# A change to a kernel

A Trainium2 kernel in raw Bass. Each change is traced through the code before it is run; then its result is given, and at the end why.

## The inputs

The reference program's inputs, by name, type and shape:

~~~text
L0_attn_x: float32 [4, 256, 256]
L0_attn_Wq: float32 [256, 256]
L0_attn_Wkv_down: float32 [64, 256]
L0_attn_Wk_up: float32 [256, 64]
L0_attn_Wv_up: float32 [256, 64]
L0_attn_Wo: float32 [256, 256]
L0_ffn_w_fc: float32 [1024, 256]
L0_ffn_w_proj: float32 [256, 1024]
~~~

## The kernel

This version passes the check below. Parts that the changes do not touch are left out, as marked.

~~~python
import concourse.bass as bass
from concourse import mybir
from contextlib import ExitStack
B, T, C, L, H, F = 4, 256, 256, 64, 16, 1024
HD = C // H
P = 128
WINDOW, SINK = 64, 4
TT_ = T // P
CC = C // P
FC = F // P
G = 4
NT = H // G
# ... lines 13 to 21 left out
def layer_kernel(nc, x, wq, wkv, wku, wvu, wo, wfc, wproj, c_idf, c_idh, c_idb, c_mask0, c_mask1,
                 c_msink, c_bias, c_mov, c_rowlo, c_gmask, c_vsmask, c_vsones, out):
    fp32, fp32r = mybir.dt.float32, mybir.dt.float32r
    bf16, fp16 = mybir.dt.bfloat16, mybir.dt.float16
# ... lines 26 to 29 left out
    with ctx:
        def sb(name, shape, dt):
            return ctx.enter_context(nc.sbuf_tensor(name, shape, dt))
        def sem(name):
            return ctx.enter_context(nc.semaphore(name))
# ... lines 35 to 52 left out
        wfc_r = sb("wfc_r", [P, FC, C], fp32)
# ... lines 54 to 59 left out
        neg_t = sb("neg_t", [P, 2, FC * C], fp16)
        tern = sb("tern", [P, 2, FC * C], fp16)
        fcT = sb("fcT", [P, CC, F], fp16)
        prT = sb("prT", [P, FC, C], fp16)
        wsum = sb("wsum", [P, 2, FC], fp32)
# ... lines 65 to 75 left out
        un = sb("un", [P, 2], fp32)
# ... lines 77 to 117 left out
        E32 = sb("E32", [P, 4, 2, 2 * T], fp32)
        EH = sb("EH", [P, G, NT, T], fp16)
        EL = sb("EL", [P, G, NT, T], fp16)
        ES32 = sb("ES32", [H * SINK, T], fp32)
        ESH = sb("ESH", [H * SINK, T], fp16)
        ESL = sb("ESL", [H * SINK, T], fp16)
        rden = sb("rden", [P, TT_, H], fp32)
        y = sb("y", [P, TT_, C], fp32)
        yhT = sb("yhT", [P, CC, T], fp16)
# ... lines 127 to 134 stand in the diff
        mvh = sb("mvh", [P, TT_, 2], fp32)
        veh = sb("veh", [P, TT_], fp32)
        rsh = sb("rsh", [P, TT_], fp32)
        ch = sb("ch", [P, TT_, F], fp32)
        t2s = sb("t2s", [P, TT_, F], fp32)
        gh = sb("gh", [P, TT_], fp32)
        ghr = sb("ghr", [P, TT_], fp32)
        ga2 = sb("ga2", [P, TT_], fp32)
        a2 = sb("a2", [P, TT_], fp32)
        t2h = sb("t2h", [P, TT_, FC, P], fp16)
        t2l = sb("t2l", [P, TT_, FC, P], fp16)
        ring = [ctx.enter_context(nc.psum_tensor(f"ring{i}", [P, 2, 512], fp32)) for i in range(3)]
        aux = ctx.enter_context(nc.psum_tensor("aux", [P, 512], fp32))
        acc = ctx.enter_context(nc.psum_tensor("acc", [P, 512], fp32))
        ps_wq, ps_wku, ps_wvu = ring[0][:, 0, :], ring[0][0:L, 1, 0:C], ring[0][0:L, 1, C:2 * C]
        ps_wkv, ps_wo = ring[1][:, 0, 0:CC * L], ring[1][:, 1, :]
# ... lines 151 to 157 left out
        ld_x = stage("ld_x", 16); ld_res = stage("ld_res", 16); st_out = primed_stage("st_out", 16)
# ... lines 159 to 162 left out
        w_tr = sem("w_tr"); w_ev = sem("w_ev"); w_sq = sem("w_sq"); w_lo = sem("w_lo"); w_thr = sem("w_thr"); w_neg = sem("w_neg"); w_sqtot = sem("w_sqtot"); bounds = sem("bounds"); roots = sem("roots"); scales = sem("scales"); undo = sem("undo"); w_abs = sem("w_abs"); w_tot = sem("w_tot"); w_tern = sem("w_tern")
# ... lines 164 to 174 left out
        s1 = stage("s1", 6); red1 = stage("red1", 6); red1s = stage("red1s", 1)
        mm_ok = stage("mm_ok", 1); m_ok = stage("m_ok", 2); mT = stage("mT", 1); mT_ok = stage("mT_ok", 1)
        s2 = stage("s2", 4); s2s = primed_stage("s2s", 1); ex = primed_stage("ex", 4); exh = stage("exh", 4); el_ok = primed_stage("el_ok", 4); exs = stage("exs", 2); els = stage("els", 1)
        pv = primed_stage("pv", TT_); y_ok = stage("y_ok", TT_); tr_y = primed_stage("tr_y", 1)
        yh_ok = stage("yh_ok", 1); yl_ok = stage("yl_ok", 1); mm_wo = primed_stage("mm_wo", 1)
        fc = stage("fc", TT_); gelu = primed_stage("gelu", TT_); ch_ok = stage("ch_ok", TT_); t2 = primed_stage("t2", TT_); gh_ok = stage("gh_ok", TT_)
        tr_h = stage("tr_h", TT_); t2h_ok = stage("t2h_ok", TT_); t2l_ok = primed_stage("t2l_ok", TT_)
        pr = primed_stage("pr", TT_); a2_ok = primed_stage("a2_ok", TT_); pool_b = stage("pool_b", 6)
        att_ok = primed_stage("att_ok", 1); ffn_ok = primed_stage("ffn_ok", TT_); xa_ok = primed_stage("xa_ok", 1); o_ok = primed_stage("o_ok", 1)
        DF, DB = 7, 10
        dve_f = stage("dve_f", DF); dve_b = stage("dve_b", DB)
        def wait(eng, st, b, k=None):
            s, per, start = st
            v = b * per + (per if k is None else k) + start
            if not isinstance(v, int) or v > start:
                eng.wait_ge(s, v)
        def wait_before(eng, st, b):
            wait(eng, st, b, 0)
# ... lines 193 to 198 left out
        USES = (
            [("fc", i, [(gelu, i + 1)]) for i in range(TT_)]
            + [("f_tr", 0, [(xl_ok, 1), (tl_ok, 1)])]
            + [("p2", r, [(exh, r + 1)]) for r in range(4)]
            + [("f_q", 0, [(q_ok, 1)]), ("f_k", 0, [(kl_ok, 1)])]
            + [("t2T", i, [(t2l_ok, i + 1)]) for i in range(TT_)]
            + [("f_v", 0, [(v_ok, 1), (vs_ok, 1)])]
            + [("f_p1", r, [(red1, r + 1)] + ([(red1s, 1)] if r == 5 else [])) for r in range(6)]
# ... lines 207 to 209 left out
        AT = {(n, i): u for u, (n, i, _) in enumerate(USES)}
        def take(eng, name, i, b, back, front):
            u = AT[(name, i)]
            v, cur = u, True
            while True:
# ... lines 215 to 221 left out
                if cur and not (front if is_front else back):
                    continue
                if not cur and not is_front and not back:
                    continue
                if not cur and is_front and not back:
                    break
                for st, k in USES[v][2]:
                    if cur:
                        wait(eng, st, b + 1 if is_front else b, k)
                    elif is_front:
                        wait(eng, st, b, k)
                    else:
# ... lines 234 to 239 stand in the diff
            with eng.Fori(0, B - 2) as b:
                body(b, True, True, True)
            body(B - 2, True, True, False)
            body(B - 1, True, False, False)
        block = ctx.enter_context(nc.Block())
        @block.sync
        def _(sp):
            sp.dma_start(idf[:], c_idf).then_inc(ld_id, 16)
            sp.dma_start(xin[:], x_v[0]).then_inc(ld_x[0], 16)
# ... lines 249 to 252 left out
            for dst, src in ((rowlo, c_rowlo), (gmask, c_gmask), (vsmask, c_vsmask), (idh, c_idh), (VSH, c_vsones),
                             (idb, c_idb), (mask0, c_mask0), (mask1, c_mask1), (msink, c_msink), (mov, c_mov),
                             (bias, c_bias)):
                view = dst[:].bitcast(mybir.dt.uint16) if dst.dtype == bf16 else dst[:]
                sp.dma_start(view, src).then_inc(ld_const, 16)
            def body(b, back, front, rows):
                if back:
                    wait_before(sp, xa_ok, b)
                    sp.dma_start(xres[:], x_v[b]).then_inc(ld_res[0], 16)
                    wait(sp, o_ok, b)
                    sp.dma_start(out_v[b], ob[:]).then_inc(st_out[0], 16)
            schedule(sp, body)
            wait(sp, st_out, B - 1)
        @block.gpsimd
        def _(pool):
            for n, (dst, v) in enumerate(((neghalf, -0.5), (wsq, 0.0), (ones, 1.0), (BDH, 0.0), (BDL, 0.0),
                                          (VH, 1.0), (VL, 0.0), (VSL, 0.0))):
                nc.gpsimd.memset(dst[:], v).then_inc(memsets, 1)
# ... lines 271 to 273 left out
            def norms():
# ... lines 275 to 277 left out
                nc.gpsimd.tensor_tensor(root[:], sq[:], rsq[:], ALU.mult).then_inc(roots, 1)
            def low_half(b, r):
                gp, tp = divmod(r, 2)
                wait(pool, ex, b, r + 1)
                wait(pool, exh, b, r + 1)
# ... lines 283 to 287 left out
            def body(b, back, front, rows):
# ... lines 289 to 292 left out
                if rows:
                    wait_apart(pool, var1, n)
                    nc.gpsimd.tensor_scalar(ve1[:], mv1[:, :, 1], LN_EPS, None, ALU.add).then_inc(pool_f[0], 1)
# ... lines 296 to 302 left out
                if front:
# ... lines 304 to 308 left out
                    nc.gpsimd.tensor_scalar(a1[:], ga1[:], gam128[:, 0:1], None, ALU.mult).then_inc(a1_ok[0], 1)
# ... lines 310 to 312 left out
                if back:
                    for i in range(TT_):
                        wait_apart(pool, gh_ok, b, i + 1)
                        nc.gpsimd.tensor_scalar(veh[:, i:i + 1], mvh[:, i, 1:2], FFN_EPS, None, ALU.add).then_inc(pool_b[0], 1)
# ... lines 317 to 319 left out
                        nc.gpsimd.tensor_tensor(ga2[:, i:i + 1], rsh[:, i:i + 1], gh[:, i:i + 1], ALU.mult).then_inc(pool_b[0], 1)
                        if i == 0:
                            wait_before(pool, ffn_ok, b)
                        wait_apart(pool, pool_b, b, 3 * i + 3)
                        nc.gpsimd.tensor_scalar(a2[:, i:i + 1], ga2[:, i:i + 1], gam128[:, 1:2], None, ALU.mult).then_inc(a2_ok[0], 1)
                if rows:
                    if not (back or front):
                        norms()
                    wait_apart(pool, gx_ok, n)
                    nc.gpsimd.tensor_scalar(ve2[:], mv2[:, :, 1], FFN_EPS, None, ALU.add).then_inc(pool_f[0], 1)
# ... lines 330 to 332 left out
                    if front:
                        wait(pool, a1_ok, n - 1)
                    nc.gpsimd.tensor_tensor(ga1[:], rs2[:], gx[:], ALU.mult).then_inc(pool_f[0], 1)
                if front:
                    if back:
                        wait(pool, pv, b)
                    wait_apart(pool, vs_ok, f, 1)
                    nc.gpsimd.tensor_copy(VSH[:, :, 0:HD], vs32[:]).then_inc(vs_ok[0], 1)
                    wait(pool, vs_ok, f, 2)
# ... lines 342 to 353 stand in the diff
            act.dma_start(wq_r[:], wq.rearrange("(c p) k -> p c k", p=P)).then_inc(ld_w[0], 16)
            act.dma_start(wkv_r[:], wkv).then_inc(ld_w[1], 16)
            act.dma_start(wvu_r[:], wvu.rearrange("(c p) k -> p c k", p=P)).then_inc(ld_w[3], 16)
            for n, w in enumerate((wq_r, wkv_r, wku_r, wvu_r, wo_r)):
                act.wait_ge(ld_w[n], 16)
                if n == 0:
                    act.wait_ge(memsets, N_SET)
                rows = w.shape[0]
# ... lines 362 to 367 left out
            nc.scalar.activation(wkvT[:, 0], ps_wkv.rearrange("p (c l) -> p c l", c=CC), ACT.Copy, scale=sc[:, 1:2]).then_inc(w_ev, 1)
            for c in range(CC):
                nc.scalar.activation(wqT[:, 0, c, :, :, :], ps_wq[:, c * C:(c + 1) * C].rearrange("p (h e) -> p h e", h=H).unsqueeze(2).to_broadcast([P, H, 2, HD]),
                                     ACT.Copy, scale=sc[:, 0:1]).then_inc(w_ev, 1)
            act.wait_ge(w_tr, 3)
            nc.scalar.activation(woT[:, 0], ps_wo.rearrange("p (c k) -> p c k", c=CC), ACT.Copy, scale=sc[:, 4:5]).then_inc(w_ev, 1)
            def up_weights():
                nc.scalar.activation(wkT[:, 0], ps_wku.rearrange("p (h e) -> p h e", h=H).unsqueeze(2).to_broadcast([L, H, 2, HD]),
                                     ACT.Copy, scale=sc[0:L, 2:3]).then_inc(w_ev, 1)
                nc.scalar.activation(wvT[:, 0], ps_wvu, ACT.Copy, scale=sc[0:L, 3:4]).then_inc(w_ev, 1)
            def body(b, back, front, rows):
                f = b + 1
                def exponentials(r):
                    gp, tp = divmod(r, 2)
                    at = (slice(None), slice(2 * gp, 2 * gp + 2), slice(2 * tp, 2 * tp + 2))
                    src = ring[AT[("p2", r)] % 3]
# ... lines 384 to 386 left out
                    nc.scalar.activation(E32[:, r], src[:], ACT.Exp, scale=un[:, 0:1]).then_inc(ex[0], 1)
                    nc.scalar.activation(EH[at].rearrange("p g t q -> p g (t q)"), src[:], ACT.Exp, scale=un[:, 0:1]).then_inc(exh[0], 1)
# ... lines 389 to 391 left out
                if back:
                    for i in range(TT_):
# ... lines 394 to 397 left out
                        nc.scalar.activation(gl[:, i, :], ring[AT[("fc", i)] % 3][:].rearrange("p a n -> p (a n)"),
                                             ACT.Gelu, scale=a1[:, i:i + 1]).then_inc(gelu[0], 1)
                if front:
                    wait(act, tr_x, f)
                    src = ring[AT[("f_tr", 0)] % 3]
                    if back:
                        wait(act, mm_q, b)
                    nc.scalar.activation(xhT[:], src[:, 0, :].rearrange("p (c t) -> p c t", c=CC), ACT.Copy).then_inc(xh_ok[0], 1)
                    if back:
                        wait(act, fc, b)
                    nc.scalar.activation(thT[:], src[:, 1, :].rearrange("p (c t) -> p c t", c=CC), ACT.Copy).then_inc(th_ok[0], 1)
                    if not back:
                        up_weights()
                if back:
                    wait(act, s2s, b)
                    wait_before(act, pv, b)
                    for e in (ES32, ESH):
                        nc.scalar.activation(e[:], aux[0:H * SINK, 0:T], ACT.Exp, scale=un[0:H * SINK, 0:1]).then_inc(exs[0], 1)
# ... lines 416 to 419 left out
                if front:
# ... lines 421 to 423 left out
                    nc.scalar.activation(latH[:], aux[0:L, 0:T], ACT.Copy).then_inc(lath_ok[0], 1)
                    nc.scalar.activation(latSH[:], aux[0:L, 0:SINK].unsqueeze(1).to_broadcast([L, H, SINK]),
                                         ACT.Copy).then_inc(lath_ok[0], 1)
# ... lines 427 to 430 left out
                if front:
                    wait(act, mm_q, f)
                    if back:
                        wait(act, q_ok, b)
                    nc.scalar.activation(qh[:], ring[AT[("f_q", 0)] % 3][:].rearrange("p a n -> p (a n)"), ACT.Copy).then_inc(qh_ok[0], 1)
                    wait(act, mm_k, f)
                    if back:
                        wait(act, s2s, b)
                    nc.scalar.activation(KH[:].rearrange("p t n -> p (t n)"), ring[AT[("f_k", 0)] % 3][:].rearrange("p a n -> p (a n)"),
                                         ACT.Copy, scale=KV_SCALE).then_inc(kh_ok[0], 1)
                def hidden_high(i):
# ... lines 442 to 448 stand in the diff
                if back and rows:
                    wait(act, nmx_ok, b + 2)
                    for i in range(TT_):
                        nc.scalar.activation(cx[:, i, :], xn[:, i, :], ACT.Identity, bias=nmx[:, i:i + 1]).then_inc(cx_ok[0], 1)
                if back:
                    hidden_high(1)
                if front:
                    wait(act, mm_v, f)
                    if back:
                        wait(act, pv, b)
                    else:
                        act.wait_ge(memsets, N_SET)
                    slot = ring[AT[("f_v", 0)] % 3]
                    nc.scalar.activation(VH[:, :, :, 0:HD], slot[:].rearrange("p a n -> p (a n)")[:, 0:3 * C]
# ... lines 463 to 469 stand in the diff
                def ffn_scaled(i):
# ... lines 471 to 491 stand in the diff
                for c in range(FC):
                    nc.scalar.activation(tern[:, 0, c * C:(c + 1) * C], wfc_r[:, c, :], ACT.Abs,
                                         accum_out=wsum[:, 0, c:c + 1]).then_inc(w_abs, 1)
            def weights_transposed():
# ... lines 496 to 504 stand in the diff
        def _(dve):
            def flat(t):
                return t.rearrange("p a n -> p (a n)")
            pro = [0]
            def did_pro(ins):
                pro[0] += 1
                ins.then_inc(dve_pro, 1)
            def settle_pro():
                dve.wait_ge(dve_pro, pro[0])
            def squared_norms():
                dve.wait_ge(w_sqtot, 1)
                nc.vector.tensor_scalar(sq[:], acc[:, 0:10].rearrange("p (a c) -> p a c", a=5)[:, :, 0], LEAST, None, ALU.max).then_inc(bounds, 1)
            def scale_factors():
                dve.wait_ge(roots, 1)
                nc.vector.tensor_scalar(sc[:], rsq[:], NORM, None, ALU.mult).then_inc(scales, 1)
                did_pro(nc.vector.tensor_scalar(rr[:, 0:1], root[:, 0:1], root[:, 2:3], 1.0 / (NORM ** 2 * HD ** 0.5), ALU.mult, ALU.mult))
                did_pro(nc.vector.tensor_scalar(rr[:, 1:2], root[:, 4:5], root[:, 3:4], NORM ** -2, ALU.mult, ALU.mult))
                settle_pro()
                nc.vector.tensor_scalar(un[:], rr[:], root[:, 1:2], 1.0 / (NORM * KV_SCALE), ALU.mult, ALU.mult).then_inc(undo, 1)
            def weight_low_halves(up):
                def low(ev, k, lo, src, hi):
                    dve.wait_ge(w_ev, ev)
                    nc.vector.scalar_tensor_tensor(out=lo, in0=src, scalar=sc[0:src.shape[0], k:k + 1], in1=hi,
                                                   op0=ALU.mult, op1=ALU.subtract).then_inc(w_lo, 1)
# ... lines 529 to 538 left out
            def weights():
                dve.wait_ge(w_tot, 1)
                did_pro(nc.vector.tensor_reduce(out=gam[:], in_=acc[:, 0:2 * FC].rearrange("p (a c) -> p a c", a=2), axis=AX.X, op=ALU.add))
                settle_pro()
                nc.vector.tensor_scalar(gam128[:], gam[:], 1.0 / (F * C * QB), None, ALU.mult).then_inc(means, 1)
                did_pro(nc.vector.tensor_scalar(thr[:], gam[:], 1.0 / (F * C), FFN_EPS, ALU.mult, ALU.add))
                settle_pro()
                nc.vector.tensor_scalar(nthr[:], thr[:], -0.5, None, ALU.mult).then_inc(w_thr, 1)
                nc.vector.tensor_scalar(thr[:], thr[:], 0.5, None, ALU.mult).then_inc(w_thr, 1)
            def weight_sums():
                dve.wait_ge(ld_wp, 16)
                nc.vector.tensor_reduce(out=wsum[:, 1, :], in_=flat(wpr_r).rearrange("p (a k) -> p a k", k=C), axis=AX.X, op=ALU.add,
# ... lines 551 to 561 left out
            def body(b, back, front, rows):
# ... lines 563 to 569 left out
                def maxima(r):
                    wait(dve, s1, f, r + 1)
                    src = ring[AT[("f_p1", r)] % 3]
                    if r < 2:
                        nc.vector.tensor_reduce(out=mx[:, 0, 8 * r:8 * r + 8], in_=src[:].rearrange("p a (t k) -> p (a t) k", t=NT),
                                                axis=AX.X, op=ALU.max).then_inc(red1[0], 1)
                    else:
                        gp, tp = divmod(r - 2, 2)
                        o = mx[:, 1, :].rearrange("p (g t) -> p g t", g=G)[:, 2 * gp:2 * gp + 2, 2 * tp:2 * tp + 2]
                        nc.vector.tensor_reduce(out=o, in_=src[:, :, 0:2 * (T - BLK)].rearrange("p a (t k) -> p a t k", t=2),
                                                axis=AX.X, op=ALU.max).then_inc(red1[0], 1)
# ... lines 581 to 588 left out
                def row_norm():
                    wait(dve, rstd1, n)
                    wait(dve, var1, n)
                    if front:
                        wait(dve, tr_x, b + 1)
                    for i in range(TT_):
                        nc.vector.tensor_scalar(xn[:, i, :], xin[:, i, :], mv1[:, i, 0:1], rs1[:, i:i + 1],
                                                ALU.subtract, ALU.mult).then_inc(xn_ok[0], 1)
# ... lines 597 to 603 left out
                    nc.vector.tensor_scalar(nmx[:], mv2[:, :, 0], -1.0, None, ALU.mult).then_inc(nmx_ok[0], 1)
                def row_scale():
# ... lines 606 to 611 left out
                    if front:
# ... lines 613 to 619 left out
                    nc.vector.tensor_scalar(gxq[:], gxr[:], QB, None, ALU.mult).then_inc(gxq_ok[0], 1)
                    if not back:
                        wait(dve, gxq_ok, n)
                        for i in range(TT_):
                            nc.vector.tensor_scalar(txs[:, i, :], cx[:, i, :], gxq[:, i:i + 1], None, ALU.mult).then_inc(tx_ok[0], 1)
                if back:
                    wait(dve, mT, b)
                    wait_before(dve, s2s, b)
                    nc.vector.tensor_copy(mov[BLK:BLK + 2 * H, :], aux[BLK:BLK + 2 * H, 0:T // 2].bitcast(bf16)).then_inc(mT_ok[0], 1)
                if not (back or front):
# ... lines 630 to 643 left out
                def hidden_scaled(i):
                    wait(dve, ch_ok, b, i + 1)
                    if i == 0:
                        wait_before(dve, a2_ok, b)
                    nc.vector.tensor_reduce(out=gh[:, i:i + 1], in_=ch[:, i, :], axis=AX.X, op=ALU.max,
                                            apply_absolute_value=True).then_inc(gh_ok[0], 1)
                    wait(dve, gh_ok, b, i + 1)
                    did(nc.vector.reciprocal(ghr[:, i:i + 1], gh[:, i:i + 1]), "b")
                    settle("b")
# ... lines 653 to 659 stand in the diff
                if front:
                    wait(dve, tr_x, f)
                    src = ring[AT[("f_tr", 0)] % 3]
                    wait(dve, xh_ok, f)
                    nc.vector.tensor_tensor(xlT[:], src[:, 0, :].rearrange("p (c t) -> p c t", c=CC), xhT[:], ALU.subtract).then_inc(xl_ok[0], 1)
                    wait(dve, th_ok, f)
                    nc.vector.tensor_tensor(tlT[:], src[:, 1, :].rearrange("p (c t) -> p c t", c=CC), thT[:], ALU.subtract).then_inc(tl_ok[0], 1)
                if front and not back:
                    weight_low_halves(up=True)
                if back:
                    hidden_scaled(0)
                if rows and (front or back):
                    row_stats()
                if front and not back:
# ... lines 674 to 678 left out
                if front:
                    wait(dve, mm_lat, f)
                    wait(dve, lath_ok, f)
                    nc.vector.tensor_tensor(latL[:], aux[0:L, 0:T], latH[:], ALU.subtract).then_inc(latl_ok[0], 1)
                    nc.vector.tensor_tensor(latSL[:], aux[0:L, 0:SINK].unsqueeze(1).to_broadcast([L, H, SINK]), latSH[:], ALU.subtract).then_inc(latl_ok[0], 1)
                if rows and (front or back):
                    row_norm()
                if front and not back:
                    weights()
                if front:
# ... lines 689 to 692 left out
                    nc.vector.scalar_tensor_tensor(out=flat(Q), in0=qh[:], scalar=rowlo[:, 0:1],
                                                   in1=ring[AT[("f_q", 0)] % 3][:].rearrange("p a n -> p (a n)"),
                                                   op0=ALU.mult, op1=ALU.add).then_inc(q_ok[0], 1)
                    wait(dve, kh_ok, f)
                    nc.vector.scalar_tensor_tensor(out=flat(KL), in0=ring[AT[("f_k", 0)] % 3][:].rearrange("p a n -> p (a n)"), scalar=KV_SCALE,
                                                   in1=flat(KH), op0=ALU.mult, op1=ALU.subtract).then_inc(kl_ok[0], 1)
                    wait(dve, kl_ok, f)
                    for d, s in ((BDH, KH), (BDL, KL)):
                        o = flat(d).rearrange("p (t n) -> p t n", t=NT)
                        o = bass.AP(o.tensor, o.offset, [o.ap[0], [P + SINK, NT], [NT * SINK, G], [1, SINK]])
                        nc.vector.tensor_tensor(o, s[:, :, 0:SINK].unsqueeze(2).to_broadcast([P, NT, G, SINK]),
                                                gmask[:].unsqueeze(1).unsqueeze(3).to_broadcast([P, NT, G, SINK]), ALU.mult).then_inc(bd_ok[0], 1)
                    if not back:
# ... lines 706 to 711 stand in the diff
                        o = (acc if i == 0 else aux)[:, 0:H * VW].rearrange("p (h d) -> p h d", h=H)
                        did(nc.vector.reciprocal(rden[:, i, :], o[:, :, HD]), "b")
                        settle("b")
                        if i == 0:
# ... lines 716 to 722 stand in the diff
                    nc.vector.scalar_tensor_tensor(out=VL[:, :, :, 0:HD], in0=ring[AT[("f_v", 0)] % 3][:].rearrange("p a n -> p (a n)")[:, 0:3 * C]
                                                   .rearrange("p (j h d) -> p j h d", j=3, h=H), scalar=KV_SCALE, in1=VH[:, :, :, 0:HD],
                                                   op0=ALU.mult, op1=ALU.subtract).then_inc(v_ok[0], 1)
                    wait(dve, mm_v, f)
                    nc.vector.scalar_tensor_tensor(out=vs32[:], in0=ring[AT[("f_v", 0)] % 3][0:H * SINK, 1, C:2 * C].rearrange("p (h d) -> p h d", h=H), scalar=KV_SCALE,
                                                   in1=vsmask[:].unsqueeze(2).to_broadcast([H * SINK, H, HD]), op0=ALU.mult, op1=ALU.mult).then_inc(vs_ok[0], 1)
                if back:
                    wait(dve, yh_ok, b)
                    wait_before(dve, mm_wo, b)
                    nc.vector.tensor_tensor(ylT[:], aux[:].rearrange("p (c t) -> p c t", c=CC), yhT[:], ALU.subtract).then_inc(yl_ok[0], 1)
                if rows and back:
                    row_scale()
                if front:
# ... lines 736 to 739 left out
                if front:
                    for r in range(3, 6):
                        maxima(r)
                    nc.vector.tensor_reduce(out=flat(smx), in_=ring[AT[("f_p1", 5)] % 3][:, 0, 512 - TT_ * H * SINK:512].rearrange("p (h s) -> p h s", s=SINK),
                                            axis=AX.X, op=ALU.max).then_inc(red1s[0], 1)
                    wait(dve, red1, f)
                    wait(dve, red1s, f)
                    nc.vector.tensor_tensor(flat(mm), flat(mx), flat(smx), ALU.max).then_inc(mm_ok[0], 1)
                    wait(dve, mm_ok, f)
                    if back:
                        wait(dve, mT, b)
                    nc.vector.tensor_scalar(mhl[:, :, 0, :], mm[:], -1.0, None, ALU.mult).then_inc(m_ok[0], 1)
# ... lines 752 to 757 stand in the diff
                assert not back or steps["b"] == DB, steps
            schedule(dve, body)
        @block.tensor
        def _(pe):
            def flat(t):
                return t.rearrange("p a n -> p (a n)")
            pe.wait_ge(ld_id, 16)
            pe.wait_ge(ld_w[0], 16)
            for c in range(CC):
# ... lines 767 to 772 left out
            for n, (w, dst) in enumerate(((wku_r, ps_wku), (wvu_r, ps_wvu))):
                pe.wait_ge(ld_w[2 + n], 16)
                for r in range(CC):
                    last = nc.tensor.transpose(dst[:, r * P:(r + 1) * P], w[:, r, :], idf[:])
# ... lines 777 to 783 left out
            nc.tensor.matmul(acc[:, 0:10], ones[:], flat(wsq), start=True, stop=True).then_inc(w_sqtot, 1)
            N_EV, N_LO = 6, 9
            HALVES = ((0, 0), (0, 1), (1, 0))
            def weight_totals():
                pe.wait_ge(w_abs, FC + 1)
                pe.wait_ge(bounds, 1)
                nc.tensor.matmul(acc[:, 0:2 * FC], ones[:], flat(wsum), start=True, stop=True).then_inc(w_tot, 1)
            def first_ternary():
                pe.wait_ge(w_tern, 1)
                pe.wait_ge(means, 1)
                wait(pe, latl_ok, 0)
                for c, dst in enumerate((acc[:], aux[:])):
                    for k in range(FC):
                        last = nc.tensor.transpose(dst.bitcast(fp16)[:, k * P:(k + 1) * P],
# ... lines 798 to 809 stand in the diff
            def body(b, back, front, rows):
                f = b + 1
                def slot(name, i=0):
                    return take(pe, name, i, b, back, front)
                def fc_tile(i):
                    if i == 0:
                        wait(pe, th_ok, b); wait(pe, tl_ok, b)
                    s = slot("fc", i)
                    for n in range(2):
                        for m, (c, src) in enumerate([(c, src) for src in (thT, tlT) for c in range(CC)]):
                            last = nc.tensor.matmul(s[:, n, :], src[:, c, i * P:(i + 1) * P], fcT[:, c, 512 * n:512 * n + 512],
                                                    start=(m == 0), stop=(m == 2 * CC - 1))
                    last.then_inc(fc[0], 1)
                def sink_scores(o):
                    wait(pe, bd_ok, f)
                    nc.tensor.matmul(o[:, 0:H * SINK], idb[:], msink[:], start=True, stop=False, skip_group_check=True)
                    for i in range(TT_):
                        for t in range(NT):
                            last = nc.tensor.matmul(o[:, i * H * SINK:(i + 1) * H * SINK], Q[:, t, i * P:(i + 1) * P], BDH[:, t, 0:H * SINK],
                                                    start=False, stop=(t == NT - 1), skip_group_check=True)
                    return last
                def window_scores(r):
# ... lines 832 to 836 left out
                    s = slot("f_p1", r)
                    q0, k0, heads, mask = (0, 0, range(NT), mask0) if r < 2 else (P, BLK, range(2 * (r % 2), 2 * (r % 2) + 2), mask1)
                    n, gp = mask.shape[1], (r if r < 2 else (r - 2) // 2)
                    for a in range(2):
                        nc.tensor.matmul(s[:, a, 0:n * len(heads)].rearrange("p (t k) -> p t k", t=len(heads)), idb[:],
                                         mask[:].unsqueeze(1).to_broadcast([P, len(heads), n]), start=True, stop=False, skip_group_check=True)
                    for j, t in enumerate(heads):
                        for a in range(2):
                            g = 32 * (2 * gp + a)
                            last = nc.tensor.matmul(s[:, a, n * j:n * j + n], Q[g:g + 32, t, q0:q0 + P], KH[g:g + 32, t, k0:k0 + n],
                                                    start=False, stop=True, skip_group_check=True)
# ... lines 848 to 850 left out
                def transposed_rows():
                    s = slot("f_tr")
# ... lines 853 to 861 left out
                def latents():
# ... lines 863 to 868 left out
                    for n, (x_half, w_half) in enumerate(HALVES):
                        for c in range(CC):
                            last = nc.tensor.matmul(aux[0:L, 0:T], wkvT[:, w_half, c, :], (xhT, xlT)[x_half][:, c, :],
                                                    start=(n == 0 and c == 0), stop=(n == 2 and c == CC - 1))
                    last.then_inc(mm_lat[0], 1)
                if back:
# ... lines 875 to 877 left out
                    for i in range(TT_):
                        last = nc.tensor.transpose(aux[BLK:BLK + 2 * H, 0:T // 2].bitcast(bf16)[:, i * P:(i + 1) * P],
# ... lines 880 to 882 left out
                    if front:
                        transposed_rows()
                    wait(pe, mT_ok, b); wait(pe, kl_ok, b)
                    nc.tensor.matmul(aux[:, 0:T], bias[:, 2 * H, :], mov[:], start=True, stop=False, skip_group_check=True)
                    for t in range(NT):
                        for K in (BDH, BDL):
                            last = nc.tensor.matmul(aux[:, 0:T], K[:, t, :], Q[:, t, :], start=False,
                                                    stop=(t == NT - 1 and K is BDL), skip_group_check=True)
                    last.then_inc(s2s[0], 1)
                    for r in range(4):
                        gp, tp = divmod(r, 2)
                        s = slot("p2", r)
                        for j in range(2):
                            for a in range(2):
                                hm = NT * (2 * gp + a) + 2 * tp + j
                                nc.tensor.matmul(s[:, a, T * j:T * j + BLK], bias[:, hm, :], mov[:, 0:BLK],
                                                 start=(j == 0), stop=False, skip_group_check=True)
                                nc.tensor.matmul(s[:, a, T * j + BLK:T * j + T], bias[:, H + hm, :], mov[:, BLK:T],
                                                 start=False, stop=False, skip_group_check=True)
                        for j in range(2):
                            t = 2 * tp + j
                            for q0, n, k0 in ((0, P, 0), (P, BLK, BLK), (P + BLK, BLK, P)):
                                for K in (KH, KL):
                                    for a in range(2):
                                        g = 32 * (2 * gp + a)
                                        last = nc.tensor.matmul(s[:, a, T * j + q0:T * j + q0 + n], K[g:g + 32, t, k0:k0 + P],
                                                                Q[g:g + 32, t, q0:q0 + n], start=False, stop=True, skip_group_check=True)
                        last.then_inc(s2[0], 1)
                        if front and r == 3:
                            latents()
                if front:
# ... lines 914 to 916 left out
                def q_products():
                    if not back:
                        pe.wait_ge(w_lo, 6)
                    s = slot("f_q")
                    for t in range(NT):
                        for n, (x_half, w_half) in enumerate(HALVES):
                            for c in range(CC):
                                last = nc.tensor.matmul(s[:, t // 2, (t % 2) * T:(t % 2 + 1) * T],
                                                        wqT[:, w_half, c, G * t:G * t + G].rearrange("p h d e -> p (h d e)"), (xhT, xlT)[x_half][:, c, :],
                                                        start=(n == 0 and c == 0), stop=(n == 2 and c == CC - 1), skip_group_check=True)
                    last.then_inc(mm_q[0], 1)
                def k_products():
                    wait(pe, lath_ok, f)
                    wait(pe, latl_ok, f)
                    if not back:
                        pe.wait_ge(w_lo, N_LO)
                    s = slot("f_k")
                    for t in range(NT):
                        for n, (l_half, w_half) in enumerate(HALVES):
                            last = nc.tensor.matmul(s[:, t // 2, (t % 2) * T:(t % 2 + 1) * T],
                                                    wkT[:, w_half, G * t:G * t + G].rearrange("p h d e -> p (h d e)"), (latH, latL)[l_half][:],
                                                    start=(n == 0), stop=(n == 2), skip_group_check=True)
# ... lines 939 to 948 stand in the diff
                            nc.tensor.matmul(o[:, 0:H * VW], probs_sink[:, i * P:(i + 1) * P], vsink[:].rearrange("p h d -> p (h d)"),
                                             start=(first and n == 0), stop=False, skip_group_check=True)
                        for h in range(H):
                            t, g = divmod(h, G)
                            parts = ((0, P, 0, 0),) if i == 0 else ((0, BLK, P, 1), (BLK, BLK, P + BLK, 2))
                            for p0, m, q0, v in parts:
                                for w, _ in parts_v:
                                    last = nc.tensor.matmul(o[p0:p0 + m, h * VW:(h + 1) * VW], probs[:, g, t, q0:q0 + m], w[:, v, h, :],
                                                            start=False, stop=not first, skip_group_check=True)
                        if not first:
                            last.then_inc(pv[0], 1)
                if front:
                    q_products()
                    k_products()
                    if not back:
# ... lines 964 to 969 stand in the diff
                    wait_before(pe, ffn_ok, b)
# ... lines 971 to 977 stand in the diff
                if front:
                    s = slot("f_v")
                    for j in range(3):
                        for n, (l_half, w_half) in enumerate(HALVES):
                            last = nc.tensor.matmul(s[:, j // 2, (j % 2) * C:(j % 2 + 1) * C], (latH, latL)[l_half][:, BLK * j:BLK * j + P],
                                                    wvT[:, w_half], start=(n == 0), stop=(n == 2), skip_group_check=True)
                    for n, (l_half, w_half) in enumerate(HALVES):
# ... lines 985 to 992 stand in the diff
                        for i in range(TT_):
# ... lines 994 to 1007 stand in the diff
                        for j in range(TT_):
                            for n, (y_half, w_half) in enumerate(HALVES):
                                for c in range(CC):
                                    last = nc.tensor.matmul(aux[:, j * C:(j + 1) * C], (yhT, ylT)[y_half][:, c, j * P:(j + 1) * P], woT[:, w_half, c, :],
                                                            start=(n == 0 and c == 0), stop=(n == 2 and c == CC - 1), skip_group_check=True)
                        last.then_inc(mm_wo[0], 1)
# ... lines 1014 to 1019 stand in the diff
def shape_constants():
    import numpy as np
    def bf16_bits(a):
        return (np.ascontiguousarray(a, np.float32).view(np.uint32) >> 16).astype(np.uint16)
    k = {}
    k["c_idf"] = np.eye(P, dtype=np.float32)
    k["c_idh"] = np.eye(P, dtype=np.float16)
    k["c_idb"] = bf16_bits(np.eye(P))
    q, j = np.arange(T)[:, None], np.arange(T)[None, :]
# ... lines 1029 to 1074 left out
~~~

## The check

Each version is built for the chip and then run in the instruction-level simulator with its race detector on. The run must end, and the outputs must be finite and agree with the reference within bounds. A version can fail by a data race, a semaphore race, a deadlock, NaN or inf, wrong values, a read of memory that it has not written, or a refusal by the build. The simulator fills memory that was never written with NaN and refuses most reads of bytes that still belong to an earlier tile.

## Change 1, to the kernel above

~~~diff
--- before.py
+++ after.py
@@ -127,8 +127,8 @@
         ylT = sb("ylT", [P, CC, T], fp16)
         xres = sb("xres", [P, TT_, C], fp32)
         att = sb("att", [P, TT_, C], fp32)
-        xat = sb("xat", [P, TT_, C], fp32)
         ffn = sb("ffn", [P, TT_, C], fp32)
+        xff = sb("xff", [P, TT_, C], fp32)
         ob = sb("ob", [P, TT_, C], fp32)
         gl = sb("gl", [P, TT_, F], fp32)
         sth = sb("sth", [P, TT_, 2, 6], fp32)
@@ -234,6 +234,10 @@
                         wait_before(eng, st, b)
                 break
             return ring[u % 3]
+        def hidden_slot(i, front):
+            return ring[AT[("t2T", i)] % 3] if front else ring[AT[("p2", 1 + i)] % 3]
+        def ffn_bank(front):
+            return acc if front else ring[AT[("p2", 3)] % 3][:, 0, :]
         def schedule(eng, body):
             body(-2, False, False, True)
             body(-1, False, True, True)
@@ -342,12 +346,13 @@
                     nc.gpsimd.tensor_tensor(VSL[:, :, 0:HD], vs32[:], VSH[:, :, 0:HD], ALU.subtract).then_inc(vs_ok[0], 1)
                 if back:
                     wait(pool, ffn_ok, b)
+                    wait(pool, ld_res, b)
+                    nc.gpsimd.tensor_tensor(xff[:], ffn[:], xres[:], ALU.add).then_inc(xa_ok[0], 1)
+                if back and front:
+                    wait(pool, xa_ok, b)
                     wait(pool, att_ok, b)
-                    wait(pool, ld_res, b)
-                    nc.gpsimd.tensor_tensor(xat[:], att[:], xres[:], ALU.add).then_inc(xa_ok[0], 1)
-                    wait(pool, xa_ok, b)
                     wait_before(pool, st_out, b)
-                    nc.gpsimd.tensor_tensor(ob[:], ffn[:], xat[:], ALU.add).then_inc(o_ok[0], 1)
+                    nc.gpsimd.tensor_tensor(ob[:], att[:], xff[:], ALU.add).then_inc(o_ok[0], 1)
             schedule(pool, body)
         @block.scalar
         def _(act):
@@ -442,7 +447,7 @@
                     wait(act, tr_h, b, i + 1)
                     if i == 0:
                         wait_before(act, pr, b)
-                    nc.scalar.activation(t2h[:, i].rearrange("p k n -> p (k n)"), ring[AT[("t2T", i)] % 3][:].rearrange("p a n -> p (a n)"),
+                    nc.scalar.activation(t2h[:, i].rearrange("p k n -> p (k n)"), hidden_slot(i, front)[:].rearrange("p a n -> p (a n)"),
                                          ACT.Copy).then_inc(t2h_ok[0], 1)
                 if back:
                     hidden_high(0)
@@ -463,7 +468,7 @@
                                          .rearrange("p (j h d) -> p j h d", j=3, h=H), ACT.Copy, scale=KV_SCALE).then_inc(vh_ok[0], 1)
                     if not back:
                         weights_transposed()
-                if back:
+                def transposed_high():
                     wait(act, tr_y, b)
                     wait_before(act, mm_wo, b)
                     nc.scalar.activation(yhT[:], aux[:].rearrange("p (c t) -> p c t", c=CC), ACT.Copy).then_inc(yh_ok[0], 1)
@@ -471,21 +476,26 @@
                     wait(act, pr, b, i + 1)
                     wait(act, a2_ok, b, i + 1)
                     if i == 0:
-                        wait_before(act, o_ok, b)
-                    nc.scalar.activation(ffn[:, i, :], acc[:, i * C:(i + 1) * C], ACT.Copy, scale=a2[:, i:i + 1]).then_inc(ffn_ok[0], 1)
-                if back:
+                        wait_before(act, xa_ok, b)
+                    nc.scalar.activation(ffn[:, i, :], ffn_bank(front)[:, i * C:(i + 1) * C], ACT.Copy, scale=a2[:, i:i + 1]).then_inc(ffn_ok[0], 1)
+                if back and front:
+                    transposed_high()
                     wait(act, pr, b)
                     ffn_scaled(0)
                     ffn_scaled(1)
+                elif back:
+                    ffn_scaled(0)
+                    ffn_scaled(1)
+                    transposed_high()
                 if back and rows:
                     n = b + 2
                     wait(act, gxq_ok, n)
                     wait(act, tr_x, f)
                     for i in range(TT_):
                         nc.scalar.activation(txs[:, i, :], cx[:, i, :], ACT.Copy, scale=gxq[:, i:i + 1]).then_inc(tx_ok[0], 1)
-                if back:
+                if back and front:
                     wait(act, mm_wo, b)
-                    wait_before(act, xa_ok, b)
+                    wait_before(act, o_ok, b)
                     nc.scalar.activation(att[:], aux[:].rearrange("p (i c) -> p i c", i=TT_), ACT.Copy, scale=un[:, 1:2]).then_inc(att_ok[0], 1)
             def weights():
                 act.wait_ge(ld_wf, 16)
@@ -496,9 +506,9 @@
                 for c, src in enumerate((acc[:], aux[:])):
                     act.wait_ge(w_tr, 4 + c)
                     nc.scalar.activation(fcT[:, c, :], src.bitcast(fp16), ACT.Copy).then_inc(w_ev, 1)
-                for j in range(2):
+                for j, src in enumerate((acc[:], aux[:])):
                     act.wait_ge(w_tr, 6 + j)
-                    nc.scalar.activation(prT[:, 4 * j:4 * j + 4, :], ring[j][:, 0, :].bitcast(fp16).rearrange("p (k c) -> p k c", k=4),
+                    nc.scalar.activation(prT[:, 4 * j:4 * j + 4, :], src.bitcast(fp16).rearrange("p (k c) -> p k c", k=4),
                                          ACT.Copy).then_inc(w_ev, 1)
             schedule(act, body)
         @block.vector
@@ -653,7 +663,7 @@
                     nc.vector.tensor_scalar(t2s[:, i, :], ch[:, i, :], ghr[:, i:i + 1], QB, ALU.mult, ALU.mult).then_inc(t2[0], 1)
                 def hidden_low(i):
                     wait(dve, t2h_ok, b, i + 1)
-                    nc.vector.tensor_tensor(t2l[:, i].rearrange("p k n -> p (k n)"), ring[AT[("t2T", i)] % 3][:].rearrange("p a n -> p (a n)"),
+                    nc.vector.tensor_tensor(t2l[:, i].rearrange("p k n -> p (k n)"), hidden_slot(i, front)[:].rearrange("p a n -> p (a n)"),
                                             t2h[:, i].rearrange("p k n -> p (k n)"), ALU.subtract).then_inc(t2l_ok[0], 1)
                 if back:
                     hidden_centred(0)
@@ -706,6 +716,8 @@
                         ternary(0)
                 if back:
                     hidden_low(0)
+                if back and not front:
+                    hidden_low(1)
                 if back:
                     for i in range(TT_):
                         wait(dve, pv, b, i + 1)
@@ -716,7 +728,7 @@
                             wait_before(dve, tr_y, b)
                         nc.vector.tensor_tensor(y[:, i, :].rearrange("p (h d) -> p h d", h=H), o[:, :, 0:HD],
                                                 rden[:, i, :].unsqueeze(2).to_broadcast([P, H, HD]), ALU.mult).then_inc(y_ok[0], 1)
-                if back:
+                if back and front:
                     hidden_low(1)
                 if front:
                     wait(dve, vh_ok, f)
@@ -752,6 +764,12 @@
                     wait(dve, m_ok, f, 1)
                     nc.vector.scalar_tensor_tensor(out=mhl[:, :, 1, :], in0=mm[:], scalar=-1.0, in1=mhl[:, :, 0, :],
                                                    op0=ALU.mult, op1=ALU.subtract).then_inc(m_ok[0], 1)
+                if back and not front:
+                    wait(dve, mm_wo, b)
+                    wait(dve, xa_ok, b)
+                    wait_before(dve, st_out, b)
+                    nc.vector.scalar_tensor_tensor(out=ob[:], in0=aux[:].rearrange("p (i c) -> p i c", i=TT_), scalar=un[:, 1:2],
+                                                   in1=xff[:], op0=ALU.mult, op1=ALU.add).then_inc(o_ok[0], 1)
                 if rows and front and not back:
                     row_scale()
                 assert not rows or steps["f"] == DF, steps
@@ -798,12 +816,12 @@
                                                    tern[:, 0, k * C + c * P:k * C + (c + 1) * P], idh[:])
                     last.then_inc(w_tr, 1)
             def second_ternary():
-                wait(pe, red1, 0)
                 pe.wait_ge(w_tern, 2)
-                for j in range(2):
+                for j, dst in enumerate((acc[:], aux[:])):
+                    pe.wait_ge(w_ev, N_EV + 1 + j)
                     for k in range(4):
                         for c in range(CC):
-                            last = nc.tensor.transpose(ring[j][:, 0, :].bitcast(fp16)[:, k * C + c * P:k * C + (c + 1) * P],
+                            last = nc.tensor.transpose(dst.bitcast(fp16)[:, k * C + c * P:k * C + (c + 1) * P],
                                                        tern[:, 1, c * F + (4 * j + k) * P:c * F + (4 * j + k + 1) * P], idh[:])
                     last.then_inc(w_tr, 1)
                 pe.wait_ge(w_ev, N_EV + 4)
@@ -939,10 +957,25 @@
                     last.then_inc(mm_k[0], 1)
                 def hidden_transposed(i):
                     wait(pe, t2, b, i + 1)
-                    s = slot("t2T", i)
+                    if front:
+                        slot("t2T", i)
+                    else:
+                        wait(pe, exh, b, 2 + i)
+                    s = hidden_slot(i, front)
                     for k in range(FC):
                         last = nc.tensor.transpose(s[:, k // 4, (k % 4) * P:(k % 4 + 1) * P], t2s[:, i, k * P:(k + 1) * P], idf[:])
                     last.then_inc(tr_h[0], 1)
+                def second_product(i):
+                    wait(pe, t2h_ok, b, i + 1)
+                    wait(pe, t2l_ok, b, i + 1)
+                    o = ffn_bank(front)
+                    if not front:
+                        wait(pe, exh, b)
+                    for k in range(FC):
+                        for src in (t2h, t2l):
+                            last = nc.tensor.matmul(o[:, i * C:(i + 1) * C], src[:, i, k, :], prT[:, k, :],
+                                                    start=(k == 0 and src is t2h), stop=(k == FC - 1 and src is t2l), skip_group_check=True)
+                    last.then_inc(pr[0], 1)
                 def values(probs, probs_sink, parts_v, first):
                     for i, o in ((0, acc), (1, aux)):
                         for n, (_, vsink) in enumerate(parts_v):
@@ -964,6 +997,8 @@
                         weight_totals()
                 if back:
                     hidden_transposed(0)
+                    if not front:
+                        hidden_transposed(1)
                     wait(pe, vs_ok, b)
                     wait(pe, exs, b)
                     wait(pe, exh, b)
@@ -971,7 +1006,11 @@
                     if front:
                         wait(pe, latl_ok, f)
                     values(EH, ESH, ((VH, VSH), (VL, VSL)), True)
-                    hidden_transposed(1)
+                    if front:
+                        hidden_transposed(1)
+                    else:
+                        second_product(0)
+                        second_product(1)
                     wait(pe, els, b)
                     wait(pe, el_ok, b)
                     values(EL, ESL, ((VH, VSH),), False)
@@ -985,8 +1024,6 @@
                         last = nc.tensor.matmul(s[0:H * SINK, 1, C:2 * C], (latSH, latSL)[l_half][:].rearrange("p h s -> p (h s)"), wvT[:, w_half],
                                                 start=(n == 0), stop=(n == 2), skip_group_check=True)
                     last.then_inc(mm_v[0], 1)
-                if front and not back:
-                    first_ternary()
                 if back:
                     wait(pe, y_ok, b)
                     for c in range(CC):
@@ -994,14 +1031,8 @@
                             last = nc.tensor.transpose(aux[:, c * T + i * P:c * T + (i + 1) * P], y[:, i, c * P:(c + 1) * P], idf[:])
                     last.then_inc(tr_y[0], 1)
                 for i in range(TT_):
-                    if back:
-                        wait(pe, t2h_ok, b, i + 1)
-                        wait(pe, t2l_ok, b, i + 1)
-                        for k in range(FC):
-                            for src in (t2h, t2l):
-                                last = nc.tensor.matmul(acc[:, i * C:(i + 1) * C], src[:, i, k, :], prT[:, k, :],
-                                                        start=(k == 0 and src is t2h), stop=(k == FC - 1 and src is t2l), skip_group_check=True)
-                        last.then_inc(pr[0], 1)
+                    if back and front:
+                        second_product(i)
                     if i == 1 and back:
                         wait(pe, yh_ok, b)
                         wait(pe, yl_ok, b)
@@ -1014,6 +1045,8 @@
                     if front:
                         for r in range(3 * i, 3 * i + 3):
                             window_scores(r)
+                    if front and not back and i == 0:
+                        first_ternary()
                 if front and not back:
                     second_ternary()
             schedule(pe, body)
~~~

### Trace

1. The diff, in order.
 - `xat` goes and `xff` [P, TT_, C] fp32 arrives, the same size.
 - `hidden_slot` and `ffn_bank` are new. With `front` false they name ring tiles of `p2`.
 - Pool: `xff = ffn + xres` increments `xa_ok`; `ob = att + xff` only if `back and front`.
 - ACT: `hidden_high` uses `hidden_slot`; `ffn_scaled` uses `ffn_bank` and waits before `xa_ok`; a new `elif back` branch; `att` only if front, waiting before `o_ok`; `prT` comes from `acc`/`aux`.
 - DVE: `hidden_low(1)` moves ahead of the `y` loop in the last trip; a new `ob` instruction there.
 - PE: `second_ternary` goes to `acc`/`aux`, `first_ternary` moves, `second_product` is factored out, and the last trip is reordered.

2. Trips: with B=4 the bodies are b=-2, -1, then 0 and 1 in the loop, then 2 (back and front) and 3 (back only). So `not front` with `back` means b=3 alone.
 `USES` in order: fc 0-1, f_tr 2, p2 3-6, f_q 7, f_k 8, t2T 9-10, f_v 11, f_p1 12-17.
 At b=3, `hidden_slot(0)` is use 4, ring[1]; `hidden_slot(1)` is use 5, ring[2]; `ffn_bank` is use 6, ring[0] bank 0.

3. Are those ring tiles free at b=3? PE does `wait(pe, exh, b, 2 + i)`, so exponentials r=1 and r=2 have left ring[1] and ring[2]. `second_product` does `wait(pe, exh, b)`, all four, so r=3 has left ring[0]. Inside `exponentials`, `exh` follows the `ex` activation on ACT, which the Trainium skill's PSUM page describes as a strict FIFO queue, and the existing `p2` release uses this same `exh` count. No fault here.

4. Is there a cycle at b=3? PE: both transposes, high `values`, both products, low `values`, `tr_y`. DVE `hidden_low(1)` now precedes `wait(dve, pv, b, i + 1)`. It needs `t2h_ok` 2, hence `tr_h` 2, hence `t2` 2, and PE issues that transpose before `values`. `hidden_scaled(1)` is in unprinted lines, but every printed DVE line from `hidden_low(0)` to the old `hidden_low(1)` lacks it, so it lies earlier. ACT runs `hidden_high(0)`, `hidden_high(1)`, then `ffn_scaled`, then `transposed_high`; `tr_y` depends on none of the later ones. No cycle appears.

5. `xff` and `xres`. Pool writes `xff` after `ffn_ok` and `ld_res`. Can `xff(b+1)` overwrite what `ob(b)` still reads, now that `ffn_scaled` waits only for `xa_ok`? SP does `wait(sp, o_ok, b)` before it issues the next `xres` load, so `ld_res(b+1)` implies `o_ok(b)`. Likewise `xa_ok` now marks both `ffn` and `xres` as read, which suits `wait_before(sp, xa_ok, b)` and the ACT wait. `att(b)` waits for `o_ok(b-1)`, its reader. Ordered.

6. The DVE `ob` at b=3: `wait(dve, mm_wo, b)` covers `aux`, `xa_ok` covers `xff`, and `wait_before(dve, st_out, b)` covers the store of the old `ob`. Its `in0` is the only tensor from PSUM and `in1` is SBUF, so it is legal. `o_ok` now has two incrementing engines, but Pool's increment for b=2 precedes `ld_res(3)`, which precedes `xa_ok(3)`, which precedes the DVE increment. No ambiguous count. `att_ok` loses its b=3 increment; the only printed waiter is Pool, and that wait is gated too.

7. Ternary transposes at b=-1. `second_ternary` waits `w_ev` at N_EV+1+j, that is 7 then 8, and ACT's `fcT` copies raise exactly those from `acc` and `aux`. The two `prT` copies give 10, matching `N_EV + 4`. `first_ternary` now runs after windows 0 to 2, whose ring slots need `v_ok`, `vs_ok` and the maxima, none of which needs `w_tr` in the printed code. The removed `red1` wait protected ring tiles that are no longer written.

8. The new `elif back` branch. Question: does dropping a wait matter? In the steady branch ACT does `wait(act, pr, b)`, meaning both increments of `pr` (two per trip), before `ffn_scaled(0)`. The new branch goes straight to `ffn_scaled(0)`, whose only wait on the matmuls is `wait(act, pr, b, i + 1)`, one increment.
 The bank: `ffn_bank(False)` is `ring[AT[("p2", 3)] % 3][:, 0, :]`, ring[0] bank 0, 512 fp32 or 2 KiB. Product 0 writes columns 0:256 and product 1 writes columns 256:512, on all 128 partitions. Both lie in one bank.

9. Timing by count. PE issues product 0 (FC=8 times two halves, 16 matmuls) and increments `pr` to its first value for b=3. It then issues `second_product(1)`: `t2h_ok` 2, `t2l_ok` 2 and `exh`. Both operands are ready early, because ACT ran `hidden_high(1)` before `ffn_scaled(0)` and DVE ran `hidden_low(1)` right after `hidden_low(0)`. Nothing there waits on `ffn_ok` for b=3.
 ACT at the same moment: `pr` first value met; `a2_ok` 1 comes from Pool out of `gh_ok` 1; `wait_before(act, xa_ok, b)` concerns b=2. It then reads `ffn_bank(front)[:, 0:C]`. So 16 PE writes to columns 256:512 and an ACT read of columns 0:256 are unordered in one bank and the same quadrants.

10. Could something else order them? `a2_ok` 1 needs `gh_ok` 1 and `ffn_ok` of b=2, neither dependent on product 1. `ffn_scaled(1)` does wait `pr` 2, but it stands after the faulty read. The disjoint columns do not help: the Trainium skill's PSUM page says a TensorE write and a ScalarE access to the same bank and quadrant collide even at different addresses, are not arbitrated, and give an error and wrong reads. Its rule is to guard by bank, not by address.

11. Weighing: the ring reuse, `xff`, `ob` and `w_ev` chains close. The unguarded pair is `ffn_scaled(0)` against `second_product(1)` at b=3, in ring[0] bank 0. The semaphores leave it unordered on every schedule, and readiness makes actual overlap likely. The forecast is a PSUM bank conflict reported as a data race.

Verdict before the run: it fails with a data race (chance of passing: 5 in 100).

### Result

The version failed with a data race.

~~~text
PsumBankConflict: PSUM bank conflict (core 0): Activation READ(ring0) and the earlier PE WRITE(ring0) both use PSUM bank 0, partitions 0-31, and nothing orders them: the earlier instruction is PE instruction #1918 and engine Activation is only synchronized with PE instructions through #1902.
Prior Instruction I-2791 :  PE Matmult out=[dt.float32@ring0_set+256:[[1024, 128], [1, 256]]] in=[dt.float16@prT_set+1792:[[2048, 128], [1, 256]], dt.float16@t2l_set+1920:[[2048, 128], [1, 128]]] start_tensor_calc=False stop_tensor_calc=True tile_size=(128, 128) tile_position=(0, 0)  update:S[pr]++1
Current Instruction I-635 : ACT Activation wait:S[xa_ok]>=4 out=[dt.float32@ffn_set:[[512, 128], [1, 256]]] in=[dt.float32@ring0_set:[[1024, 128], [1, 256]], 0, dt.float32@a2_set:[[2, 128], [1, 1]], 0] func=ActivationFunctionType.Copy  update:S[ffn_ok]++1
~~~

## Trying a fix

Steps 8 to 10 found it. PE #1918 is the last of the 16 matmuls of `second_product(1)` (output at `ring0_set+256`); Activation is synchronized only through #1902, where product 0 ends. The read at `ring0_set` is `ffn_scaled(0)`; the `elif back` branch lacks `wait(act, pr, b)`.

~~~diff
--- before.py
+++ after.py
@@ -485,4 +485,5 @@
                     ffn_scaled(1)
                 elif back:
+                    wait(act, pr, b)
                     ffn_scaled(0)
                     ffn_scaled(1)
~~~

The full count of `pr` orders both products, hence every write to the bank, before the first `ffn_scaled` read. The risk is a cycle, but `second_product(1)` needs only `t2h_ok`, `t2l_ok` and `exh`, all raised without `ffn_ok` or `yh_ok` of that trip. No count changes. What remains is a second fault hidden behind this one, for instance in the reordered last trip or its new `ob` instruction; steps 3 to 6 make that unlikely. Chance of passing: 90 in 100.

The patched version passed the check.

The passing run confirms that the missing order was the only fault the check met; it shows nothing of a chip, where the patched version was not run. The patch cures the fault: both products finish before ACT reads their bank. It gives up only the overlap of `ffn_scaled(0)` with `second_product(1)` in the last trip, which is unsafe while both use one bank and the same quadrants. The try named only the waits inside `second_product(1)`; PE also issues it behind the transposes and the high `values`, whose waits on `t2`, `vs_ok`, `exs` and `exh` do not need `ffn_ok` or `yh_ok` of that trip either. No part of the change is undone, and no other printed place needs the same repair.

## Why change 1 failed

The deciding rule is the Trainium skill's PSUM page: two engines on one bank and quadrant collide even at disjoint columns, and the hardware does not arbitrate. If the accesses overlapped on a chip, the run would end with an error status and the reads would mostly be wrong (not run).

Before the change, the single `if back:` branch ran `wait(act, pr, b)` ahead of `ffn_scaled(0)` in the last trip too, so both products were complete in `acc` before ACT read it.

The trace in hindsight. The forecast was right, and steps 8 to 10 decided it: the missing wait, the shared bank and the search for any other ordering.

Step 7 is false in "windows 0 to 2, whose ring slots need `v_ok`, `vs_ok` and the maxima". Those are uses 12 to 14. At b=-1 window 1 follows `f_q`, so `q_ok`, and window 2 follows `f_v`, so `v_ok` and `vs_ok`. The maxima gate the slots of uses 15 to 17. Its clause that none of these needs `w_tr` is false too: ACT's `VH` copy, which `v_ok` needs, stands behind `act.wait_ge(w_tr, 3)`. The ternary transposes raise only counts 4 to 7, and ACT waits for those after the `VH` copy. The step's conclusion stands.

Step 4 placed `hidden_scaled(1)` in left-out lines, and step 7 leaned on printed code alone. The patched version passes, which settles the doubts of steps 3 to 7 for the simulator.

To carry over. When a branch is copied for a special trip, compare its waits with the original's. A wait for the matmuls of some columns of a PSUM bank does not allow another engine's read while PE still writes other columns of that bank in the same quadrant.
